# A change to a kernel

A Trainium2 kernel in raw Bass. Each change is traced through the code before it is run; then its result is given, and at the end why.

## The inputs

The reference program's inputs, by name, type and shape:

~~~text
x: float32 [10000, 512]
src: int32 [5000]
dst: int32 [5000]
edge_attr_64: float32 [5000, 64]
L0_gnn_W_e: float32 [64, 512]
L0_gnn_b_e: float32 [512]
L0_gnn_W1: float32 [512, 1024]
L0_gnn_b1: float32 [1024]
L0_gnn_g1: float32 [1024]
L0_gnn_beta1: float32 [1024]
L0_gnn_W2: float32 [1024, 512]
L0_gnn_b2: float32 [512]
L0_gnn_g2: float32 [512]
L0_gnn_beta2: float32 [512]
L0_gnn_eps: float32 []
L0_ffn_controller: float32 [512, 16, 4]
L0_ffn_f1: float32 [512, 16, 4, 32]
L0_ffn_f2: float32 [16, 4, 32, 512]
~~~

## The kernel

This version passes the check below. Parts that the changes do not touch are left out, as marked.

~~~python
import numpy as np
import concourse.bass as bass
from concourse import mybir
from contextlib import ExitStack
F32 = mybir.dt.float32
F32R = mybir.dt.float32r
I32 = mybir.dt.int32
ALU = mybir.AluOpType
ACT = mybir.ActivationFunctionType
AX = mybir.AxisListType
N, H = 10000, 512
E, ED = 5000, 64
P = 128
KH = H // P
F = 2 * H
KF = F // P
EPS = 1e-5
EP, ET = 125, 40
EW = 4
EN = ET // EW
# ... lines 21 to 26 left out
SUB = 4
RT = CW // SUB
GT = 16
NE, NS, FF = 16, 4, 32
ES = NE * NS
GB = P // GT
TB = 8
BW = TB * P
# ... lines 35 to 40 stand in the diff
    eng.wait_ge(*met)
    for sem, value in found:
        eng.wait_ge(sem, value)
def edge_aggregate(nc, sem, psum, ident, x, src, dst, edge_attr, W_e, b_e, agg, W1, w1, vectors, vec, w2):
    with ExitStack() as ctx:
        def sb(name, shape, dt=F32):
            return ctx.enter_context(nc.sbuf_tensor(name, shape, dt))
        zeros = sb("zeros", [P, ZC])
        web = sb("web", [ED + 1, H])
        before = sb("before", [P, EW * EP])
        trash, mhalf = sb("trash", [P, EW]), sb("mhalf_e", [P, EW])
        scol, dcol = sb("scol", [P, ET], I32), sb("dcol", [P, ET], I32)
        ea = sb("ea", [EP, ET, ED])
# ... lines 54 to 56 left out
        eaT = sb("eaT", [ED + 1, 2, EW * EP])
        xg = sb("xg", [P, XW * EW, H])
        st, mv = sb("est", [P, ET, 6]), sb("emv", [P, ET, 2])
        ve, rs, nb = sb("eve", [P, ET]), sb("ers", [P, ET]), sb("enb", [P, ET])
        sel = [[sb(f"sel{i}_{j}", [P, (j + 1) * EP], F32R) for j in range(EW)] for i in range(3)]
# ... lines 62 to 68 stand in the diff
        lds, ldd, lde = sem("src_loaded"), sem("dst_loaded"), sem("attr_loaded")
        gat = [sem(f"rows_gathered{i}") for i in range(XW)]
        sca = sem("rows_added")
        zr, dcf, drp, sl, ct = sem("zeros_ready"), sem("dstf"), sem("dst_row_psum"), sem("sel_ready"), sem("cnt_ready")
        aw, gn, ix = sem("away_ready"), sem("gone_ready"), sem("idx_ready")
        bst, bag, vpe, rst, nbr = sem("estats"), sem("emeanvar"), sem("evar_eps"), sem("erstd"), sem("emean_rstd")
        prr, msr, mhr, mlr = sem("pre_ready"), sem("msg_ready"), sem("msg_hi_ready"), sem("msg_lo_ready")
        tpr, etr, emr, cpr, cbr = sem("ea_transposed"), sem("eaT_ready"), sem("emb_ready"), sem("comb_psum"), sem("comb_ready")
# ... lines 77 to 84 left out
        with nc.Block() as block:
            @block.sync
            def _(sp):
                sp.wait_ge(const, 2)
                sp.dma_start(scol[0:EP, :], src.rearrange("(p i) -> p i", i=ET)).then_inc(lds, 16)
                sp.dma_start(dcol[0:EP, :], dst.rearrange("(p i) -> p i", i=ET)).then_inc(ldd, 16)
                attr = edge_attr.rearrange("(p i) d -> p i d", i=ET)
                for p0, p1 in ((0, EP // 16 * 16), (EP // 16 * 16, EP)):
                    sp.dma_start(ea[p0:p1, :, :], attr[p0:p1]).then_inc(lde, 16)
                sp.dma_start(web[0:ED, :], W_e).then_inc(wld, 16)
                sp.dma_start(web[ED:ED + 1, :], b_e.rearrange("(a n) -> a n", a=1)).then_inc(wld, 16)
# ... lines 96 to 106 left out
                sp.dma_start(vec["eps"][:, :], vectors["eps"].rearrange("(a n) -> a n", a=1).to_broadcast([P, 1]))\
                    .then_inc(vld, 16)
                sp.wait_ge(vld, 16 * len(vec))
                sp.wait_ge(sca, 16 * ET)
            @block.scalar
            def _(act):
                def attributes(w):
# ... lines 114 to 120 stand in the diff
                        act.wait_ge(prr, t + 1)
                        nc.scalar.activation(xg[0:EP, s, :], xg[0:EP, s, :], ACT.Relu, bias=nb[0:EP, t:t + 1]).then_inc(msr, 1)
                        act.wait_ge(msr, t + 1)
                        if w >= 2:
                            act.wait_ge(cpr, EW * (w - 1))
                        nc.scalar.activation(mhi[0:EP, t % (2 * EW), :], xg[0:EP, s, :], ACT.Copy).then_inc(mhr, 1)
                def collect(w):
                    if w >= 2:
# ... lines 129 to 142 stand in the diff
            def _(pool):
                nc.gpsimd.memset(scol[:, :], 0).then_inc(const, 1)
                nc.gpsimd.iota(dcol[:, :].rearrange("p (w i) -> p w i", i=EW), pattern=[[0, EN], [P, EW]], base=N,
                               channel_multiplier=1).then_inc(const, 1)
                nc.gpsimd.memset(before[:, :], 1.0).then_inc(const, 1)
                pool.wait_ge(const, 3)
                nc.gpsimd.affine_select(out=before[:, :], in_=before[:, :], compare_op=ALU.is_gt, fill=0.0,
                                        base=(EW - 1) * EP, pattern=[[-1, EW * EP]], channel_multiplier=1).then_inc(const, 1)
# ... lines 151 to 154 left out
                nc.gpsimd.memset(eaT[ED:ED + 1, :, :], 1.0).then_inc(const, 1)
# ... lines 156 to 166 left out
                def root(w):
                    a, b = w * EW, (w + 1) * EW
                    pool.wait_ge(vpe, w + 1)
                    nc.gpsimd.tensor_tensor(rs[0:EP, a:b], ve[0:EP, a:b], mhalf[0:EP, :], ALU.pow).then_inc(rst, 1)
                def scatter(w):
# ... lines 172 to 174 left out
                    for t in window(w):
                        pool.wait_ge(cbr, t + 1)
                        nc.gpsimd.indirect_dma_start(
                            out=agg, out_offset=bass.IndirectOffsetOnAxis(ap=idx[:, t:t + 1], axis=0),
                            in_=comb[:, t % (2 * EW), :], in_offset=None, compute_op=ALU.add).then_inc(sca, 16)
# ... lines 180 to 193 left out
            def _(dve):
                nc.vector.memset(zeros[:, :], 0.0).then_inc(zr, 1)
                nc.vector.memset(comb[:, :, :], 0.0).then_inc(zr, 1)
# ... lines 197 to 201 left out
                def matches(w):
                    a, b = w * EW, (w + 1) * EW
                    dve.wait_ge(drp, w + 1)
                    if w >= 3:
                        dve.wait_ge(cpr, EW * (w - 2))
                    for t in window(w):
                        i = t % EW
                        nc.vector.tensor_scalar(sel[w % 3][i][0:EP, :], drow[0:EP, 0:(i + 1) * EP],
                                                dcolf[0:EP, t:t + 1], None, ALU.is_equal).then_inc(sl, 1)
                    nc.vector.tensor_tensor(away[:, a:b], trash[:, :], dcolf[:, a:b], ALU.subtract).then_inc(aw, 1)
                    for t in window(w):
                        i = t % EW
                        dve.wait_ge(sl, t + 1)
                        nc.vector.tensor_tensor_reduce(out=scr[i][0:EP, :], in0=sel[w % 3][i][0:EP, :].bitcast(F32),
                                                       in1=before[0:EP, (EW - 1 - i) * EP:EW * EP], scale=1.0, scalar=0.0,
                                                       op0=ALU.mult, op1=ALU.max, accum_out=cnt[0:EP, t:t + 1]).then_inc(ct, 1)
                    dve.wait_ge(aw, w + 1)
                    dve.wait_ge(ct, b)
                    nc.vector.tensor_tensor(gone[:, a:b], away[:, a:b], cnt[:, a:b], ALU.mult).then_inc(gn, 1)
                    dve.wait_ge(gn, w + 1)
                    nc.vector.tensor_tensor(idx[:, a:b], gone[:, a:b], dcolf[:, a:b], ALU.add).then_inc(ix, 1)
                def statistics(w):
                    a, b = w * EW, (w + 1) * EW
                    dve.wait_ge(gat[w % XW], 16 * EW * (w // XW + 1))
                    for t in window(w):
                        nc.vector.bn_stats(st[0:EP, t, :], xg[0:EP, slot(t), :]).then_inc(bst, 1)
                    for t in window(w):
                        dve.wait_ge(bst, t + 1)
                        nc.vector.bn_aggr(mv[0:EP, t, :], st[0:EP, t, :]).then_inc(bag, 1)
                    dve.wait_ge(bag, b)
                    nc.vector.tensor_scalar_add(ve[0:EP, a:b], mv[0:EP, a:b, 1], EPS).then_inc(vpe, 1)
                def combine(w):
                    a, b = w * EW, (w + 1) * EW
                    dve.wait_ge(rst, w + 1)
                    nc.vector.scalar_tensor_tensor(out=nb[0:EP, a:b], in0=mv[0:EP, a:b, 0], scalar=-1.0, in1=rs[0:EP, a:b],
                                                   op0=ALU.mult, op1=ALU.mult).then_inc(nbr, 1)
                    dve.wait_ge(nbr, w + 1)
# ... lines 239 to 245 stand in the diff
                    for t in window(w):
                        dve.wait_ge(mhr, t + 1)
# ... lines 248 to 262 stand in the diff
                dve.wait_ge(w1l, KH)
# ... lines 264 to 274 stand in the diff
                        pe.wait_ge(sl, EW * w)
                    for t in window(w):
                        j = t % EW
                        last = nc.tensor.transpose(drow[0:EP, j * EP:(j + 1) * EP], dcolf[0:EP, t:t + 1].to_broadcast([EP, EP]),
                                                   ident[0:EP, 0:EP])
                    last.then_inc(drp, 1)
                def embed(w):
# ... lines 282 to 302 stand in the diff
                spread(0)
                pe.wait_ge(lde, 32)
# ... lines 305 to 318 stand in the diff
    dve.wait_ge(hi_done, k + 1)
    nc_v.tensor_tensor(lo[:, k, :], whole[:, k, :], hi[:, k, :].bitcast(F32), ALU.subtract).then_inc(lo_done, 1)
def product(nc, out, w_hi, w_lo, a_hi, a_lo, chunks, m, ready=None):
    cols = slice(m * P, (m + 1) * P)
    for k in range(chunks):
# ... lines 324 to 327 left out
        last = nc.tensor.matmul(out, w_lo[:, k, cols], a_hi[:, k, :], start=False, stop=(k == chunks - 1))
    return last
def gnn_up(nc, sem, psum, ident, mhalf, x, agg, w1, vec, h1T, stats1, W2, w2):
    with ExitStack() as ctx:
        def sb(name, shape, dt=F32):
            return ctx.enter_context(nc.sbuf_tensor(name, shape, dt))
# ... lines 334 to 340 left out
        ve, rs, rse = sb("ve", [P, SUB]), sb("rs", [P, SUB]), sb("rse", [P, SUB])
# ... lines 342 to 344 left out
        tb, mb = psum[0:KH], psum[4:8]
# ... lines 346 to 357 left out
        def chunks(eng, body):
# ... lines 359 to 364 left out
        def static(c, least):
            return isinstance(c, int) and c < least
        with nc.Block() as block:
            @block.sync
            def _(sp):
                def load(c, b):
                    if not static(c, 2):
                        sp.wait_ge(hrd, (c - 1) * SUB)
                    for table, to, done in ((x, xt, ldx), (agg, at, lda)):
                        rows = table[span(c), :].rearrange("(j p) h -> p j h", p=RT)
                        for p0, p1 in ((0, RT // 16 * 16), (RT // 16 * 16, RT)):
                            sp.dma_start(to[b][p0:p1, :, :], rows[p0:p1]).then_inc(done[b], 16)
# ... lines 377 to 400 left out
            def _(pool):
                def root(c, b):
                    pool.wait_ge(vpe, c + 1)
                    nc.gpsimd.tensor_tensor(rs[0:RT, :], ve[0:RT, :], mhalf[0:RT, 0:SUB], ALU.pow).then_inc(rst, 1)
# ... lines 405 to 491 left out
            def _(pe):
                def turn(c, b):
                    if static(c, 1):
                        for j in range(SUB):
                            pe.wait_ge(hrd, j + 1)
                            for k in range(KH):
                                last = nc.tensor.transpose(tb[k][:, j * RT:(j + 1) * RT],
# ... lines 499 to 504 left out
                    for k in range(KH):
                        for j in range(SUB):
                            last = nc.tensor.transpose(tb[k][:, j * RT:(j + 1) * RT], ht[0:RT, j, k * P:(k + 1) * P],
# ... lines 508 to 535 left out
def gnn_down(nc, sem, psum, mhalf, h1T, vec, w2, h2T, stats1, stats2):
    with ExitStack() as ctx:
        def sb(name, shape, dt=F32):
            return ctx.enter_context(nc.sbuf_tensor(name, shape, dt))
        whi, wlo = w2["hi"], w2["lo"]
        b2c, gc, bc = vec["b2"], vec["g1"], vec["beta1"]
        mv, ve, rs = sb("mv1", [P, KF, 2]), sb("ve1", [P, KF]), sb("rs1", [P, KF])
# ... lines 543 to 558 left out
        def static(c, least):
            return isinstance(c, int) and c < least
        def chunks(eng, body):
# ... lines 562 to 568 left out
        with nc.Block() as block:
# ... lines 570 to 623 left out
            def _(act):
                act.wait_ge(nrm[5], 1)
                def nonlinear(c, b):
# ... lines 627 to 630 left out
                    for k in range(KF):
# ... lines 632 to 638 left out
                        nc.scalar.activation(ahi[b][:, k, :], aw[:, k, :], ACT.Copy).then_inc(hir, 1)
                def evict(c, b):
# ... lines 641 to 643 left out
                    for m in range(KH):
                        act.wait_ge(mmr, c * KH + m + 1)
                        nc.scalar.activation(h2o[b][:, m, :], psum[(4 * b + m)][:, 0:CW], ACT.Identity,
# ... lines 647 to 657 left out
            def _(pe):
                def multiply(c, b):
                    if not static(c, 1):
                        pe.wait_ge(lor, (c + 1) * KF)
                    for m in range(KH):
                        if not static(c, 2):
                            pe.wait_ge(evr, (c - 2) * KH + m + 1)
                        part = (lambda k: pe.wait_ge(lor, k + 1)) if static(c, 1) and m == 0 else None
                        product(nc, psum[4 * b + m][:, 0:CW], whi, wlo, ahi[b], alo[b], KF, m, part).then_inc(mmr, 1)
                chunks(pe, multiply)
def mixture(nc, sem, psum, ident, mhalf, x, h2T, x1d, vec, controller, f1, f2, out, stats2):
    with ExitStack() as ctx:
        def sb(name, shape, dt=F32):
            return ctx.enter_context(nc.sbuf_tensor(name, shape, dt))
        f1s = sb("f1s", [P, KH, ES * FF])
        f2s = sb("f2s", [P, NE, H])
        cts = sb("controller_s", [P, KH, 2 * ES])
        yT = sb("yT", [P, KH, ES, TB * GB])
        ibd = sb("inner_bd", [P, NE, TB, NS, GB])
# ... lines 677 to 684 left out
        ve, rs = sb("vex", [P, 1]), sb("rsx", [P, 1])
        xn = sb("xn2", [P, H])
        xhi = [sb(f"xn2_hi{i}", [P, H], F32R) for i in range(2)]
        xlo = [sb(f"xn2_lo{i}", [P, H], F32R) for i in range(2)]
# ... lines 689 to 695 stand in the diff
        x1b = [sb(f"x1_back{i}", [P, H]) for i in range(2)]
        rep = sb("rep", [P, QB * P], F32R)
        eye = sb("eye", [P, ES], F32R)
        repf = x1b[0]
# ... lines 700 to 707 stand in the diff
        cst, cstv = sem("ffn_const"), sem("ffn_const_v")
        ldh = [sem(f"h2_loaded{i}") for i in range(2)]
        ldx = [sem(f"x_loaded{i}") for i in range(2)]
        x1s = [sem(f"x1_stored{i}") for i in range(2)]
# ... lines 712 to 715 left out
        xnr, xhr, xlr, t2, xTr = sem("xn2_ready"), sem("xn2_hi_r"), sem("xn2_lo_r"), sem("xn2_transposed"), sem("xn2T_ready")
        pnr = sem("perm_new_ready")
        lgp, lgr, mxr, pTr = sem("logits_psum"), sem("logits_ready"), sem("max_ready"), sem("permT_ready")
        ptp, pbr, yp, yr = sem("perm_transposed"), sem("perm_bd_ready"), sem("y_psum"), sem("y_ready")
        inp, inv, ina = sem("inner_psum"), sem("inner_ready_v"), sem("inner_ready_a")
        rp, rr, ip, ihr, ilr = sem("r_psum"), sem("r_ready"), sem("inter_psum"), sem("inter_hi_r"), sem("inter_lo_r")
        fp, otr = sem("final_psum"), sem("out_ready")
        CONSTV = GT + 8
        def static(c, least):
            return isinstance(c, int) and c < least
        def row(k, j):
            if isinstance(k, int) and k * TB + j >= (NB - 1) * TB:
                return N - BW + (k - (NB - 1)) * BW + j * P
# ... lines 729 to 731 left out
        def blocks(eng, body):
            for k in range(NB + 1):
                body(k if k < NB else None, k - 1 if k > 0 else None)
        UNITS = TB * QB
        QE = NE // QB
        def exists(k, j):
            return k is not None and not (isinstance(k, int) and k == NB - 1 and j >= TB)
        def schedule(front, back):
            if front is not None and static(front, 1):
# ... lines 741 to 751 left out
            for m in range(TB):
                new, next_ = exists(front, m + 2), exists(front, m + 1)
                u = m * QB
                if front is not None:
                    yield "spread", m
                if back is not None and m == 0:
# ... lines 758 to 769 left out
                    yield "rows", m
                    yield "inner", 3
                    yield "unit", u + 2
                    yield "low", u + 2
                    if next_:
                        yield "logits", m + 1
# ... lines 776 to 783 stand in the diff
                    yield "unit", u + 1
                    yield "low", u + 1
                    yield "unit", u + 2
# ... lines 787 to 790 left out
                    yield "low", u + 3
                    if new:
                        yield "stats", m + 2
# ... lines 794 to 815 stand in the diff
                    yield "norm", m + 2
                if exists(front, m + 3 + (m + 1) % 2):
                    yield "silu", ((m + 4) // 2, (m % 2) * KH // 2, (m % 2 + 1) * KH // 2)
                if back is not None:
                    yield "final", m
                    yield "result", m
            if front is not None:
                yield "inner", 0
        def relu(op, q, s, *more):
            return op(ibd[32 * s:32 * s + 32, QE * q:QE * q + QE, :, s, :],
                      bD[q % 2][32 * s:32 * s + 32, 0:QE * TB * GB].rearrange("p (e j g) -> p e j g", e=QE, g=GB), *more)
        def unit_of(kb, u):
            return kb * UNITS + u
        def block_of(q, k, kb):
            return k if q == 0 else kb
        with nc.Block() as block:
            @block.sync
            def _(sp):
                def load_weights(i):
                    if i < KH:
                        sp.dma_start(f1s[:, i, :], f1[i * P:(i + 1) * P].rearrange("p e s f -> p (e s f)")).then_inc(wf1, 16)
                    elif i < KH + F2P:
                        es = slice((i - KH) * (NE // F2P), (i - KH + 1) * (NE // F2P))
# ... lines 839 to 864 left out
                def body(k, kb):
# ... lines 866 to 873 left out
                    if k is None:
                        for b in range(2):
                            sp.wait_ge(ots[b], 16 * (TB // 2) * (NB - 1))
# ... lines 877 to 890 left out
                for b in range(2):
                    sp.wait_ge(ots[b], 16 * (TB // 2) * NB)
            @block.gpsimd
            def _(pool):
# ... lines 895 to 897 left out
                nc.gpsimd.iota(pidx[:, :], pattern=[[0, 1]], base=0, channel_multiplier=1).then_inc(cst, 1)
# ... lines 899 to 903 left out
                pool.wait_ge(cstv, 1)
                nc.gpsimd.affine_select(out=repf[:, :], in_=repf[:, :], compare_op=ALU.is_ge, fill=0.0, base=0,
                                        pattern=[[1, QB * P]], channel_multiplier=-GB).then_inc(cst, 1)
                pool.wait_ge(cst, 5)
                nc.gpsimd.affine_select(out=repf[:, :], in_=repf[:, :], compare_op=ALU.is_ge, fill=0.0, base=GB - 1,
                                        pattern=[[-1, QB * P]], channel_multiplier=GB).then_inc(cst, 1)
                def root(k, j):
                    t = k * TB + j
                    pool.wait_ge(vpe, t + 1)
                    nc.gpsimd.tensor_tensor(rs[:, :], ve[:, :], mhalf[:, 0:1], ALU.pow).then_inc(rst, 1)
                def split(k, j):
                    t = k * TB + j
                    free = [] if static(t, 2) else [(yp, (t - 1) * KH)]
                    wait_apart(pool, (cst, 6), (xnr, t + 1), *free)
                    nc.gpsimd.tensor_copy(xhi[j % 2][:, :], xn[:, :]).then_inc(xhr, 1)
                    pool.wait_ge(xhr, t + 1)
                    nc.gpsimd.tensor_tensor(xlo[j % 2][:, :], xn[:, :], xhi[j % 2][:, :].bitcast(F32),
                                            ALU.subtract).then_inc(xlr, 1)
# ... lines 922 to 926 left out
                def body(k, kb):
                    for what, n in schedule(k, kb):
                        if what == "spread" and kb is None:
                            keep(k, n)
                        if what == "rows" and k is not None:
                            keep(k, n)
                        if what == "stats":
                            root(k, n)
                        if what == "norm":
# ... lines 936 to 938 left out
            def _(dve):
                norm_constants(nc, dve, None, gc, bc, stats2, mv2, ve2, rs2, sc, sh, nrm, KH, None)
                nc.vector.memset(repf[:, :], 1.0).then_inc(cstv, 1)
                for t in range(GT):
                    nc.vector.memset(tie[:, t:t + 1], float(np.linspace(0.0, 1e-6, GT, dtype=np.float32)[t])).then_inc(cstv, 1)
# ... lines 944 to 955 stand in the diff
                    t = k * TB + j
                    dve.wait_ge(t1, t + 1)
                    dve.wait_ge(ldx[j % 2], by2(t, j % 2, 16))
                    nc.vector.tensor_tensor(x1[j % 2][:, :], x1[j % 2][:, :], bA[:, :], ALU.add).then_inc(x1r, 1)
                def statistics(k, j):
                    t = k * TB + j
                    dve.wait_ge(x1r, t + 1)
                    nc.vector.bn_stats(st[:, :], x1[j % 2][:, :]).then_inc(bst, 1)
                    wait_apart(dve, (cstv, CONSTV), (bst, t + 1))
                    nc.vector.bn_aggr(mv[:, :], st[:, :]).then_inc(bag, 1)
                    dve.wait_ge(bag, t + 1)
                    nc.vector.tensor_scalar_add(ve[:, :], mv[:, 1:2], EPS).then_inc(vpe, 1)
                def normalize(k, j):
                    t = k * TB + j
                    dve.wait_ge(rst, t + 1)
                    if not static(t, 1):
                        dve.wait_ge(t2, t)
                        dve.wait_ge(xlr, t)
                    nc.vector.tensor_scalar(xn[:, :], x1[j % 2][:, :], mv[:, 0:1], rs[:, 0:1],
                                            ALU.subtract, ALU.mult).then_inc(xnr, 1)
                def select(k, j):
# ... lines 977 to 979 left out
                    nc.vector.tensor_tensor(lg3, bL.rearrange("p (g t) -> p g t", t=GT),
                                            tie[:, :].unsqueeze(1).to_broadcast([P, GB, GT]), ALU.add).then_inc(lgr, 1)
# ... lines 982 to 987 left out
                    nc.vector.tensor_tensor(pn[j % 2][:, :].rearrange("p (g t) -> p g t", t=GT), lg3,
                                            mx[:, :].unsqueeze(2).to_broadcast([P, GB, GT]), ALU.is_equal).then_inc(pnr, 1)
                def spread(k, j):
                    t = k * TB + j
# ... lines 992 to 999 stand in the diff
                    if not static(t, 1):
                        dve.wait_ge(fp, t * QB)
                    nc.vector.tensor_tensor(rbd[:, :, :], bA[:, :].rearrange("p (b t) -> p b t", t=P),
                                            mrt[:, :].unsqueeze(1).to_broadcast([P, QB, P]), ALU.mult).then_inc(rr, 1)
                def inter_low(kb, u):
                    q = unit_of(kb, u)
                    dve.wait_ge(ihr, q + 1)
                    if not static(q, QB):
                        dve.wait_ge(fp, q - QB + 1)
                    nc.vector.tensor_tensor(ilo[u % QB][:, :], bI[u % QB][:, :], ihi[u % QB][:, :].bitcast(F32),
                                            ALU.subtract).then_inc(ilr, 1)
                def result(kb, j):
                    t = kb * TB + j
                    dve.wait_ge(fp, (t + 1) * QB)
                    dve.wait_ge(ldb[j % 2], by2(t, j % 2, 16))
                    nc.vector.tensor_tensor(x1b[j % 2][:, :], bA[:, :], x1b[j % 2][:, :], ALU.add).then_inc(otr, 1)
                def body(k, kb):
                    for what, n in schedule(k, kb):
                        if what == "turn_g":
                            new_tile(k, n)
                        if what == "stats":
                            statistics(k, n)
                        if what == "norm":
                            normalize(k, n)
                        if what == "select":
                            select(k, n)
                        if what == "spread":
                            spread(k, n)
                        if what == "low":
                            inter_low(kb, n)
                        if what == "rows":
                            back_rows(kb, n)
                        if what == "result":
                            result(kb, n)
                        if what == "inner":
                            dve.wait_ge(inp, block_of(n, k, kb) * QB + n + 1)
                            for s in range(0, NS, 2):
                                relu(nc.vector.tensor_scalar_max, n, s, 0.0).then_inc(inv, 1)
                blocks(dve, body)
            @block.scalar
            def _(act):
                act.wait_ge(nrm[5], 1)
                def nonlinear(k, p, c0, c1):
                    pair = k * (TB // 2) + p
                    act.wait_ge(ldh[p % 2], by2(pair, p % 2, 16))
# ... lines 1045 to 1067 stand in the diff
                            if not static(q, QB):
                                act.wait_ge(fp, q - QB + 1)
                            nc.scalar.activation(ihi[n % QB][:, :], bI[n % QB][:, :], ACT.Copy).then_inc(ihr, 1)
                        if what == "turn_x":
# ... lines 1072 to 1075 left out
                            nc.scalar.activation(xT[:, :, :], bB[:, :].rearrange("p (k n) -> p k n", n=P),
                                                 ACT.Copy).then_inc(xTr, 1)
                        if what == "inner":
                            act.wait_ge(inp, block_of(n, k, kb) * QB + n + 1)
                            for s in range(1, NS, 2):
                                relu(nc.scalar.activation, n, s, ACT.Relu).then_inc(ina, 1)
                blocks(act, body)
            @block.tensor
            def _(pe):
                def turn_g(k, kb, j):
# ... lines 1086 to 1089 left out
                    if kb is not None and not (static(kb, 1) and j == 2):
                        pe.wait_ge(otr, kb * TB + j - 2)
                    for c in range(KH):
                        last = nc.tensor.transpose(bA[:, c * P:(c + 1) * P],
                                                   h2[(j // 2) % 2][:, c, (j % 2) * P:(j % 2 + 1) * P], ident[:, :])
                    last.then_inc(t1, 1)
                def turn_x(k, j):
                    t = k * TB + j
                    pe.wait_ge(xnr, t + 1)
                    if not static(t, 1):
                        pe.wait_ge(pbr, t)
                    for c in range(KH):
                        last = nc.tensor.transpose(bB[:, c * P:(c + 1) * P], xn[:, c * P:(c + 1) * P], ident[:, :])
                    last.then_inc(t2, 1)
                def logits(k, j):
                    t = k * TB + j
                    pe.wait_ge(xTr, t + 1)
                    if static(t, 1):
                        pe.wait_ge(wctl, 32)
                        pe.wait_ge(cstv, CONSTV)
                    for c in range(KH):
                        last = nc.tensor.matmul(bL, cts[:, c, :], xT[:, c, :], start=(c == 0), stop=(c == KH - 1))
                    last.then_inc(lgp, 1)
                def turn_p(k, j):
# ... lines 1114 to 1135 stand in the diff
                    if not static(kb * TB + j, 1):
                        pe.wait_ge(otr, kb * TB + j)
                    pe.wait_ge(pTr, kb * TB + j + 1)
                    for b in range(QB):
# ... lines 1140 to 1147 stand in the diff
                        pe.wait_ge(inv, (kb * QB + b + 1) * 2)
                        pe.wait_ge(ina, (kb * QB + b + 1) * 2)
                    if not static(q, QB):
                        pe.wait_ge(ilr, q - QB + 1)
                    for i in range(NS):
                        e = QE * b + i
                        last = nc.tensor.matmul(bI[b][32 * i:32 * i + 32, :],
                                                ibd[:, e, j, :, :].rearrange("p s g -> p (s g)"), f2s[:, e, :],
                                                start=True, stop=True)
                    last.then_inc(ip, 1)
                def final(kb, j):
                    pe.wait_ge(rr, kb * TB + j + 1)
                    for b in range(QB):
                        pe.wait_ge(ilr, unit_of(kb, j * QB + b) + 1)
                        nc.tensor.matmul(bA[:, :], rbd[:, b, :], ihi[b][:, :], start=(b == 0), stop=False)
                        nc.tensor.matmul(bA[:, :], rbd[:, b, :], ilo[b][:, :], start=False, stop=(b == QB - 1))\
                            .then_inc(fp, 1)
                def inner(k, q):
                    if q == 0:
                        if static(k, 1):
                            pe.wait_ge(wf1, 16 * KH)
                        pe.wait_ge(yr, (k + 1) * TB * KH)
                    else:
                        if q >= 2:
                            pe.wait_ge(inv, (k * QB + q - 1) * 2)
                            pe.wait_ge(ina, (k * QB + q - 1) * 2)
                    for e in range(QE * q, QE * q + QE):
                        for c in range(KH):
                            for s in range(NS):
                                es = e * NS + s
                                last = nc.tensor.matmul(
                                    bD[q % 2][32 * s:32 * s + 32, (e % QE) * 64:(e % QE) * 64 + 64],
                                    f1s[:, c, es * FF:(es + 1) * FF], yT[:, c, es, :],
                                    start=(c == 0), stop=(c == KH - 1))
                    last.then_inc(inp, 1)
                def body(k, kb):
                    for what, n in schedule(k, kb):
                        if what == "turn_g":
                            turn_g(k, kb, n)
                        if what == "turn_x":
                            turn_x(k, n)
                        if what == "logits":
# ... lines 1190 to 1203 stand in the diff
                            inner(block_of(n, k, kb), n)
                blocks(pe, body)
def gnn_mixture(nc, x, src, dst, edge_attr, W_e, b_e, W1, b1, g1, beta1, W2, b2, g2, beta2, eps,
                controller, f1, f2, out):
# ... lines 1208 to 1210 left out
    x1d = nc.dram_tensor("x1", [NB * BW, H], F32, kind="Internal").ap()
    with ExitStack() as ctx:
        psum = [ctx.enter_context(nc.psum_tensor(f"bank{i}", [P, 512], F32)) for i in range(8)]
        ident = ctx.enter_context(nc.sbuf_tensor("ident", [P, P], F32))
        mhalf = ctx.enter_context(nc.sbuf_tensor("mhalf", [P, KF], F32))
        stats2 = ctx.enter_context(nc.sbuf_tensor("stats2", [P, KH, NCH * 6], F32))
        def sem(name):
            return ctx.enter_context(nc.semaphore(name))
# ... lines 1219 to 1222 left out
        with nc.Block() as block:
            @block.gpsimd
            def _(pool):
                nc.gpsimd.memset(ident[:, :], 0.0).then_inc(identity, 1)
                pool.wait_ge(identity, 1)
                nc.gpsimd.affine_select(out=ident[:, :], in_=ident[:, :], compare_op=ALU.not_equal, fill=1.0,
# ... lines 1229 to 1235 left out
        with nc.sbuf_tensor("stats1", [P, KF, NCH * 6], F32) as stats1, ExitStack() as second:
            def split_buffers(ctx, name, chunks, width):
                return {part: ctx.enter_context(nc.sbuf_tensor(f"{name}_{part}", [P, chunks, width], F32R))
                        for part in ("hi", "lo")}
            w2 = split_buffers(second, "w2", KF, H)
            with ExitStack() as first:
# ... lines 1242 to 1245 left out
                edge_aggregate(nc, sem, psum, ident, x, src, dst, edge_attr, W_e, b_e, agg, W1, w1, vectors, vec, w2)
                gnn_up(nc, sem, psum, ident, mhalf, x, agg, w1, vec, h1T, stats1, W2, w2)
            gnn_down(nc, sem, psum, mhalf, h1T, vec, w2, h2T, stats1, stats2)
        mixture(nc, sem, psum, ident, mhalf, x, h2T, x1d, vec, controller, f1, f2, out, stats2)
# ... lines 1250 to 1267 left out
~~~

## The check

Each version is built for the chip and then run in the instruction-level simulator with its race detector on. The run must end, and the outputs must be finite and agree with the reference within bounds. A version can fail by a data race, a semaphore race, a deadlock, NaN or inf, wrong values, a read of memory that it has not written, or a refusal by the build. The simulator fills memory that was never written with NaN and refuses most reads of bytes that still belong to an earlier tile. The race detector takes semaphore waits and drains, with what follows from them, as order. Queue order serves between TensorE's matmuls and transposes, except in the row-tile case below; on another engine it does not order a compute instruction's write after an earlier compute instruction's read, whatever the distance. It also counts as data races, when nothing orders them, two engines on one PSUM bank and 32-partition quadrant, reads included; two matmuls from different row tiles of one tiling mode into one bank and quadrant; and two Pool instructions in which different Q7 cores both read or both write the same 16 partitions, the cores being counted from each operand's start partition. A wait on an engine's compute instruction covers its earlier compute instructions. Most reads of SBUF or PSUM bytes last written under another tensor's name are refused, padding included.

## Change 1, to the kernel above

~~~diff
--- before.py
+++ after.py
@@ -35,6 +35,8 @@
 NB = -(-N // BW)
 F2P = 4
 QB = ES // GT
+GH = GB // 2
+HP = P // 2
 UB = 3
 def wait_apart(eng, met, *waits):
     found = [(sem, value if isinstance(value, int) else eng.to_reg(value)) for sem, value in waits]
@@ -62,7 +64,7 @@
         scr = [sb(f"scr{j}", [P, (j + 1) * EP]) for j in range(EW)]
         comb = sb("comb", [P, 2 * EW, H])
         mhi, mlo = w2["hi"], w2["lo"]
-        tp, emb, drow, cps = psum[0:2], psum[2:4], psum[4], psum[5:8]
+        tp, drow, emb, cps = psum[0], psum[1], psum[2:6], psum[6:8]
         wld, const = sem("edge_w_loaded"), sem("edge_const")
         zeroed = [sem(f"zeroed{i}") for i in range(ZQ)]
         vld, w1ld, w1h, w1l = sem("vectors_loaded"), sem("w1_loaded"), sem("w1_hi_done"), sem("w1_lo_done")
@@ -114,7 +116,7 @@
                     act.wait_ge(tpr, w + 1)
                     if w >= 2:
                         act.wait_ge(emr, EW * (w - 1))
-                    nc.scalar.activation(eaT[0:ED, w % 2, :], tp[w % 2][0:ED, 0:EW * EP], ACT.Copy).then_inc(etr, 1)
+                    nc.scalar.activation(eaT[0:ED, w % 2, :], tp[0:ED, 0:EW * EP], ACT.Copy).then_inc(etr, 1)
                 def messages(w):
                     for t in window(w):
                         s = slot(t)
@@ -129,14 +131,14 @@
                         act.wait_ge(sca, 16 * EW * (w - 1))
                     for t in window(w):
                         act.wait_ge(cpr, t + 1)
-                        nc.scalar.activation(comb[0:EP, t % (2 * EW), :], cps[t % 3][0:EP, :], ACT.Copy).then_inc(cbr, 1)
+                        nc.scalar.activation(comb[0:EP, t % (2 * EW), :], cps[t % 2][0:EP, :], ACT.Copy).then_inc(cbr, 1)
                 act.wait_ge(const, CONST)
                 attributes(0)
                 for w in range(EN):
+                    if w >= 1:
+                        collect(w - 1)
                     if w + 1 < EN:
                         attributes(w + 1)
-                    if w >= 1:
-                        collect(w - 1)
                     messages(w)
                 collect(EN - 1)
             @block.gpsimd
@@ -239,7 +241,7 @@
                     for t in window(w):
                         dve.wait_ge(emr, t + 1)
                         nc.vector.scalar_tensor_tensor(out=xg[0:EP, slot(t), :], in0=xg[0:EP, slot(t), :],
-                                                       scalar=rs[0:EP, t:t + 1], in1=emb[t % 2][0:EP, :],
+                                                       scalar=rs[0:EP, t:t + 1], in1=emb[t % EW][0:EP, :],
                                                        op0=ALU.mult, op1=ALU.add).then_inc(prr, 1)
                     if w >= 2:
                         dve.wait_ge(cpr, EW * (w - 1))
@@ -248,15 +250,17 @@
                         nc.vector.tensor_tensor(mlo[0:EP, t % (2 * EW), :], xg[0:EP, slot(t), :],
                                                 mhi[0:EP, t % (2 * EW), :].bitcast(F32), ALU.subtract).then_inc(mlr, 1)
                 matches(0)
+                matches(1)
                 statistics(0)
                 statistics(1)
-                statistics(2)
                 for w in range(EN):
-                    if w + 1 < EN:
-                        matches(w + 1)
                     combine(w)
+                    if w == 0:
+                        statistics(2)
                     if w + 3 < EN:
                         statistics(w + 3)
+                    if w + 2 < EN:
+                        matches(w + 2)
                 dve.wait_ge(w1ld, 16)
                 for k in range(KH):
                     split_weight(nc.vector, w1["whole"], w1["hi"], w1["lo"], w1h, w1l, k)
@@ -264,11 +268,11 @@
             @block.tensor
             def _(pe):
                 def turn(w):
-                    if w >= 2:
-                        pe.wait_ge(etr, w - 1)
+                    if w >= 1:
+                        pe.wait_ge(etr, w)
                     for t in window(w):
                         j = t % EW
-                        last = nc.tensor.transpose(tp[w % 2][0:ED, j * EP:(j + 1) * EP], ea[:, t, :], ident[0:EP, 0:EP])
+                        last = nc.tensor.transpose(tp[0:ED, j * EP:(j + 1) * EP], ea[:, t, :], ident[0:EP, 0:EP])
                     last.then_inc(tpr, 1)
                 def spread(w):
                     if w >= 1:
@@ -282,21 +286,21 @@
                     pe.wait_ge(etr, w + 1)
                     for t in window(w):
                         j = t % EW
-                        if t >= 2:
-                            pe.wait_ge(prr, t - 1)
-                        nc.tensor.matmul(emb[t % 2][0:EP, :], eaT[:, w % 2, j * EP:(j + 1) * EP], web[:, :],
+                        if t >= EW:
+                            pe.wait_ge(prr, t - EW + 1)
+                        nc.tensor.matmul(emb[t % EW][0:EP, :], eaT[:, w % 2, j * EP:(j + 1) * EP], web[:, :],
                                          start=True, stop=True).then_inc(emr, 1)
                 def add_up(w):
                     pe.wait_ge(mlr, EW * (w + 1))
                     for t in window(w):
                         j = t % EW
-                        if t >= 3:
-                            pe.wait_ge(cbr, t - 2)
+                        if t >= 2:
+                            pe.wait_ge(cbr, t - 1)
                         for i in range(j, EW):
                             s = (w % 2) * EW + i
                             pick = sel[w % 3][i][0:EP, j * EP:(j + 1) * EP]
-                            nc.tensor.matmul(cps[t % 3][0:EP, :], pick, mhi[0:EP, s, :], start=(i == j), stop=False)
-                            last = nc.tensor.matmul(cps[t % 3][0:EP, :], pick, mlo[0:EP, s, :], start=False,
+                            nc.tensor.matmul(cps[t % 2][0:EP, :], pick, mhi[0:EP, s, :], start=(i == j), stop=False)
+                            last = nc.tensor.matmul(cps[t % 2][0:EP, :], pick, mlo[0:EP, s, :], start=False,
                                                     stop=(i == EW - 1))
                         last.then_inc(cpr, 1)
                 pe.wait_ge(dcf, 1)
@@ -305,14 +309,15 @@
                 turn(0)
                 pe.wait_ge(wld, 32)
                 pe.wait_ge(const, CONST)
+                spread(1)
+                embed(0)
                 for w in range(EN):
+                    if w + 2 < EN:
+                        spread(w + 2)
                     if w + 1 < EN:
-                        spread(w + 1)
                         turn(w + 1)
-                    if w >= 1:
-                        add_up(w - 1)
-                    embed(w)
-                add_up(EN - 1)
+                        embed(w + 1)
+                    add_up(w)
 def split_weight(dve, whole, hi, lo, hi_done, lo_done, k):
     nc_v = dve
     nc_v.tensor_copy(hi[:, k, :], whole[:, k, :]).then_inc(hi_done, 1)
@@ -689,7 +694,7 @@
         xT = sb("xn2_T", [P, KH, P])
         lg, mx = sb("logits", [P, P]), sb("logits_max", [P, GB])
         tie = sb("tie", [P, GT])
-        pbd = sb("perm_bd", [P, ES, GB], F32R)
+        pbd = sb("perm_bd", [P, ES, GH], F32R)
         rbd = sb("back_bd", [P, QB, P], F32R)
         ihi = [sb(f"inter_hi{i}", [P, H], F32R) for i in range(QB)]
         ilo = [sb(f"inter_lo{i}", [P, H], F32R) for i in range(QB)]
@@ -700,8 +705,9 @@
         pidx, pq = sb("pidx", [P, 1], I32), sb("pq", [P, 2], I32)
         pqf = sb("pqf", [P, 2])
         gid, tgid = sb("gid", [P, GB]), x1b[1][:, 0:P]
-        mtg, mrt = sb("mask_token_group", [P, GB]), sb("mask_row_token", [P, P])
+        mtg, mrt = sb("mask_token_group", [P, GH]), sb("mask_row_token", [P, P])
         bA, bB, bD, bI = psum[0], psum[1], psum[2:4], psum[4:8]
+        bY = [bD, bI[0:2]]
         bL, bP = bB[:, 0:P], bB[:, 0:ES]
         wctl, wf1, wf2 = sem("controller_loaded"), sem("f1_loaded"), sem("f2_loaded")
         nrm = [sem(n) for n in ("h2_agg", "h2_var_eps", "h2_rstd", "scale2_ready", "mean_scaled2", "shift2_ready")]
@@ -776,8 +782,7 @@
                     yield "unit", u + 3
                     yield "low", u + 3
                     if front is not None:
-                        yield "sum_a", m
-                        yield "sum_b", m
+                        yield "sums", m
                 elif back is not None:
                     yield "unit", u
                     yield "low", u
@@ -794,22 +799,19 @@
                     if next_:
                         yield "turn_x", m + 1
                     if front is not None:
-                        yield "sum_a", m
+                        yield "sums", m
                     yield "rows", m
                     if next_:
                         yield "logits", m + 1
-                    if front is not None:
-                        yield "sum_b", m
                 else:
                     if new:
                         yield "turn_g", m + 2
                         yield "stats", m + 2
                     if next_:
                         yield "turn_x", m + 1
-                    yield "sum_a", m
+                    yield "sums", m
                     if next_:
                         yield "logits", m + 1
-                    yield "sum_b", m
                 if next_:
                     yield "select", m + 1
                 if new:
@@ -944,12 +946,12 @@
                 nc.vector.tensor_copy(eye[:, :], ident[:, 0:ES]).then_inc(cstv, 1)
                 dve.wait_ge(cst, 6)
                 nc.vector.tensor_copy(rep[:, :], repf[:, :]).then_inc(cstv, 1)
-                nc.vector.tensor_scalar(pq[:, 0:1], pidx[:, :], 4, None, ALU.logical_shift_right).then_inc(cstv, 1)
+                nc.vector.tensor_scalar(pq[:, 0:1], pidx[:, :], 4, GH - 1, ALU.logical_shift_right, ALU.bitwise_and).then_inc(cstv, 1)
                 nc.vector.tensor_scalar(pq[:, 1:2], pidx[:, :], GB - 1, None, ALU.bitwise_and).then_inc(cstv, 1)
                 dve.wait_ge(cstv, GT + 5)
                 nc.vector.tensor_copy(pqf[:, :], pq[:, :]).then_inc(cstv, 1)
                 dve.wait_ge(cstv, GT + 6)
-                nc.vector.tensor_scalar(mtg[:, :], gid[:, :], pqf[:, 0:1], None, ALU.is_equal).then_inc(cstv, 1)
+                nc.vector.tensor_scalar(mtg[:, :], gid[:, 0:GH], pqf[:, 0:1], None, ALU.is_equal).then_inc(cstv, 1)
                 nc.vector.tensor_scalar(mrt[:, :], tgid[:, :], pqf[:, 1:2], None, ALU.is_equal).then_inc(cstv, 1)
                 dve.wait_ge(cstv, CONSTV)
                 def new_tile(k, j):
@@ -992,8 +994,8 @@
                     dve.wait_ge(ptp, t + 1)
                     if not static(t, 1):
                         dve.wait_ge(yp, t * KH)
-                    nc.vector.tensor_tensor(pbd[:, :, :], bP.unsqueeze(2).to_broadcast([P, ES, GB]),
-                                            mtg[:, :].unsqueeze(1).to_broadcast([P, ES, GB]), ALU.mult).then_inc(pbr, 1)
+                    nc.vector.tensor_tensor(pbd[:, :, :], bP.unsqueeze(2).to_broadcast([P, ES, GH]),
+                                            mtg[:, :].unsqueeze(1).to_broadcast([P, ES, GH]), ALU.mult).then_inc(pbr, 1)
                 def back_rows(kb, j):
                     t = kb * TB + j
                     dve.wait_ge(rp, t + 1)
@@ -1045,23 +1047,21 @@
                     for c in range(c0, c1):
                         nc.scalar.activation(h2[p % 2][:, c, :], h2[p % 2][:, c, :], ACT.Silu, bias=sh[:, c:c + 1],
                                              scale=sc[:, c:c + 1]).then_inc(gr, 1)
-                def to_yT(k, j, c):
-                    t = k * TB + j
-                    act.wait_ge(yp, t * KH + c + 1)
-                    nc.scalar.activation(yT[:, c, :, j * GB:(j + 1) * GB],
-                                         bD[c % 2][:, :].rearrange("p (e g) -> p e g", g=GB), ACT.Copy).then_inc(yr, 1)
+                def to_yT(k, j, c, r):
+                    t = k * TB + j
+                    act.wait_ge(yp, t * KH + c + r + 1)
+                    nc.scalar.activation(yT[:, c:c + 2, :, j * GB + r * GH:j * GB + (r + 1) * GH],
+                                         bY[c // 2][r][:, :].rearrange("p (c e g) -> p c e g", c=2, g=GH), ACT.Copy).then_inc(yr, 1)
                 def body(k, kb):
                     for what, n in schedule(k, kb):
                         if what == "silu":
                             nonlinear(k, *n)
-                        if what == "sum_a":
+                        if what == "sums":
                             if n == 0 and not static(k, 1):
                                 act.wait_ge(inp, k * QB)
-                            to_yT(k, n, 0)
-                            to_yT(k, n, 1)
-                        if what == "sum_b":
-                            to_yT(k, n, 2)
-                            to_yT(k, n, 3)
+                            for c in range(0, KH, 2):
+                                for r in range(2):
+                                    to_yT(k, n, c, r)
                         if what == "unit":
                             q = unit_of(kb, n)
                             act.wait_ge(ip, q + 1)
@@ -1114,22 +1114,29 @@
                     t = k * TB + j
                     pe.wait_ge(pnr, t + 1)
                     nc.tensor.matmul(bP, pn[j % 2][:, :], eye[:, :], start=True, stop=True).then_inc(ptp, 1)
-                def sums(k, j, chunks):
-                    t = k * TB + j
-                    if chunks[0] == 0:
-                        pe.wait_ge(pbr, t + 1)
-                        pe.wait_ge(xlr, t + 1)
-                        if j == 0 and not static(k, 1):
-                            pe.wait_ge(inv, k * QB * 2)
-                            pe.wait_ge(ina, k * QB * 2)
-                    for c in chunks:
-                        q = t * KH + c
-                        if not static(q, 2):
-                            pe.wait_ge(yr, q - 1)
-                        o = bD[c % 2][:, :]
-                        r = pbd[:, :, :].rearrange("p e g -> p (e g)")
-                        nc.tensor.matmul(o, xhi[j % 2][:, c * P:(c + 1) * P], r, start=True, stop=False)
-                        nc.tensor.matmul(o, xlo[j % 2][:, c * P:(c + 1) * P], r, start=False, stop=True).then_inc(yp, 1)
+                def sums(k, kb, j):
+                    t = k * TB + j
+                    pe.wait_ge(pbr, t + 1)
+                    pe.wait_ge(xlr, t + 1)
+                    if j == 0 and not static(k, 1):
+                        pe.wait_ge(inv, k * QB * 2)
+                        pe.wait_ge(ina, k * QB * 2)
+                    if not static(t, 1):
+                        pe.wait_ge(yr, t * KH)
+                    for h in range(2):
+                        if h and kb is not None:
+                            pe.wait_ge(ilr, unit_of(kb, j * QB + 1) + 1)
+                        done = {}
+                        for c in (2 * h, 2 * h + 1):
+                            for part in (xhi, xlo):
+                                for r in range(2):
+                                    rows = slice(r * HP, (r + 1) * HP)
+                                    done[r] = nc.tensor.matmul(
+                                        bY[h][r][:, (c % 2) * HP * GH:(c % 2 + 1) * HP * GH],
+                                        part[j % 2][rows, c * P:(c + 1) * P],
+                                        pbd[rows, :, :].rearrange("p e g -> p (e g)"), start=part is xhi, stop=part is xlo)
+                        for r in range(2):
+                            done[r].then_inc(yp, 1)
                 def rows(k, kb, j):
                     if exists(k, j + 2):
                         pe.wait_ge(x1r, k * TB + j + 3)
@@ -1140,8 +1147,10 @@
                         last = nc.tensor.matmul(bA[:, b * P:(b + 1) * P], rep[:, b * P:(b + 1) * P], pT[:, j, :],
                                                 start=True, stop=True)
                     last.then_inc(rp, 1)
-                def inter(kb, u):
+                def inter(k, kb, u):
                     j, b, q = u // QB, u % QB, unit_of(kb, u)
+                    if b < 2:
+                        pe.wait_ge(yr, (k * TB + j if k is not None else NB * TB) * KH)
                     if static(kb, 1) and u == 0:
                         pe.wait_ge(wf2, 16 * F2P)
                     if j == 0:
@@ -1190,14 +1199,12 @@
                             logits(k, n)
                         if what == "spread":
                             turn_p(k, n)
-                        if what == "sum_a":
-                            sums(k, n, (0, 1))
-                        if what == "sum_b":
-                            sums(k, n, (2, 3))
+                        if what == "sums":
+                            sums(k, kb, n)
                         if what == "rows":
                             rows(k, kb, n)
                         if what == "unit":
-                            inter(kb, n)
+                            inter(k, kb, n)
                         if what == "final":
                             final(kb, n)
                         if what == "inner":
~~~

### Trace

1. Hunks in order.
 - Constants: GH = 4, HP = 64.
 - Edge banks: `tp` is bank 0, `drow` bank 1, `emb` banks 2-5, `cps` banks 6-7.
 - ACT: eaT is read from the single `tp`; collect uses `cps[t % 2]` and moves before `attributes(w + 1)`.
 - DVE: combine reads `emb[t % EW]`; matches(1) comes up front, statistics(2) after combine(0), matches(w + 2) at the end of each trip.
 - PE: new waits in turn, embed and add_up; new loop order.
 - Mixture: `pbd` and `mtg` are halved, `bY` = banks [[2,3],[4,5]], and sum_a/sum_b merge into "sums".
 - `pq` gains a bitwise_and and `mtg` reads `gid[:, 0:GH]`.
 - `to_yT` takes (c, r). `sums` uses 64-row matmuls in four banks with a wait on `ilr`. `inter` gains a wait on `yr`.

2. Edge bank reuse.
 - tp: turn(w) waits `etr >= w`, so the ACT copy of window w-1 has finished. w=1 waits 1 and w=9 waits 9.
 - drow: spread(w) keeps `sl >= EW*w`. spread(2) waits 8, all eight tensor_scalar reads of matches 0 and 1. Only those read drow.
 - emb: embed tile t waits `prr >= t-3`. Tile 4 waits 1 (tile 0 consumed) and tile 39 waits 36 (tile 35). Both use bank slot t%4.
 - cps: tile t waits `cbr >= t-1`. Tile 2 waits 1 (tile 0 copied) and tile 39 waits 38 (tile 37). The slot parity agrees.
 - Engines therefore meet in no bank without a wait between them.

3. Edge SBUF reuse.
 - eaT[w%2]: attributes(w) waits `emr >= EW*(w-1)`, embeds through w-2. Embedding a window earlier on PE does not weaken this.
 - sel[w%3]: matches(3), issued in DVE trip 1, waits cpr 4, which is add_up(0). matches(9), in trip 7, waits cpr 28, which is add_up(6). Both are right.
 - mhi/mlo: their waits on cpr are unchanged and count windows.
 - comb: collect still waits on sca.

4. Can the new edge order deadlock? First trips:
 - PE does spread(0), turn(0), spread(1) (sl 4 from matches(0)) and embed(0) (etr 1). DVE's matches(1) needs drp 2 from spread(1), which comes after waits on dcf, loads, constants and sl 4 only.
 - PE trip 0: spread(2) needs sl 8. turn(1) needs etr 1. embed(1) needs etr 2, from attributes(1) in ACT trip 0, and prr 1..4 from combine(0). combine(0) needs rst 1, emr 4 and then messages(0), which follows attributes(1).
 - add_up(0) needs mlr 4; its tile 2 needs cbr 1, from collect(0) at the start of ACT trip 1, which now depends only on cpr. It closes.

5. Middle trip w=4.
 - PE spread(6) needs sl 24, matches(5), in DVE trip 3. matches(5) needs drp 6 (spread(5), PE trip 3) and cpr 12 (add_up(2)).
 - embed(5) needs etr 6, from attributes(5) in ACT trip 4, behind collect(3). collect(3) needs add_up(3), PE trip 3, already issued. embed(5) also needs prr through 20, combine(4).
 - add_up(4) needs mlr 20, so messages(4), ACT trip 4.
 - At w=9 neither spread nor turn is issued; add_up(9) waits mlr 40, given by combine(9).

6. Pool's edge loop is left out; does its order still suffice? Before the change, add_up(w) stood behind spread(w+2), hence matches(w+1), hence statistics(w+2). Now spread(w+2) again needs matches(w+1), which follows statistics(w+2) in DVE trip w-1. The gather dependency is the same. statistics(2) now follows combine(0), which takes from Pool only gather 0 and root(0). A Pool stop at root(2) holds up nothing combine(0) needs. add_up(w) newly follows embed(w+1), but its prr counts come from combine(w), already required by mlr. add_up(w) needs no root(w+1). Nothing in the printed lines makes a cycle.

7. Mask values. `pq[:, 0:1]` becomes (p>>4)&3, both int bit operations on int32, so raw-bit mode keeps them exact. Row 64 gives 0 and row 127 gives 3. `gid` formerly matched p>>4 in 0..7; its fill is left out, and columns 0:4 should hold 0..3. cstv counts stay 1+16+1+1+2+1+1+1 = 24 = CONSTV.

8. Values and shapes in sums. Half r sums tokens 64r..64r+63, and column (c%2)*256 + e*4 + g holds group 4r+g. `to_yT` writes `yT[:, c:c+2, :, j*8+4r : j*8+4r+4]` from a `(c e g)` view with 2*64*4 = 512 columns. For c=2, r=1 the bank is bY[1][1] = 5, the one PE wrote at h=1, r=1. All groups 0..7 are covered. The operands are K=64, M=128, N=256: xhi rows and pbd rows both start at partition 0 or 64, legal row tiles.

9. Accumulation bits. The Trainium skill's PSUM page says a first_mm clears the bits of the whole bank over its quadrants. Bank 2 receives xhi c0 (start), xlo c0 (stop), then xhi c1 (start), xlo c1. The c0 group is finished before c1 clears, and its data stays. Bank 3 likewise, for r=1. No group is broken.

10. Row tiles. Do two row tiles meet in one bank? r=0 goes only to banks 2 and 4, r=1 only to 3 and 5. Against full-row matmuls queue order may not serve. Inner to sums in banks 2-3 goes through `inv` and `ina`. Sums to inner 0 goes through `yr >= (k+1)*32`, and inner 1 follows that wait. Inter to sums in banks 4-5 waits `ilr >= unit+1`. Sums to inter waits `yr`. All four handovers are semaphores.

11. Does `ilr` cover the ACT read of bI? inter_low waits `ihr >= q+1` before the subtraction that increments ilr. Thus ilr for unit 1 carries ACT's copy and DVE's read of units 0 and 1. Banks 6 and 7 are not written by sums. In block 0 kb is None and no unit has run.

12. Counts of yp and yr. Each gets four per tile. Tile 0 waits yp 1, 2, 3, 4; tile 79 waits 317..320. inter(k=1, j=0) waits yr 32, and with k None waits 320, the total. sums(t) waits yr 4t. Could yp 1 be met by r=1's increment instead of r=0's? They are issued r=0 first. The Trainium skill's TensorE page says concurrent tiles' matmuls start and end in program order, so the first increment is r=0's.

13. Mixture deadlock. PE sums(m) comes after units u..u+3 and their lows in both back branches. ACT has unit copies before its sums, DVE has lows before its next select. unit u of tile m+1 waits yr of tile m, which ACT copied earlier in its own order. logits(m+1) now follows all of sums(m); it needs xTr from ACT's turn_x, which is ahead of ACT's sums. DVE's select waits on logits but no `low` of tile m is behind it. Closed.

14. Other reuse. pbd: spread waits `yp >= t*KH`, all eight pairs of matmuls of the previous tile. xhi/xlo: split waits yp 4(t-1), tiles through t-2. yT at n=0 waits `inp >= k*QB`. SBUF only shrinks.

15. Weighing. No fault was found. The riskiest new access is the 64-row matmul into banks 4 and 5, shared with inter; `pe.wait_ge(ilr, unit_of(kb, j * QB + 1) + 1)` and the `yr` wait in inter close it. What remains is the ordering of the two row tiles' yp increments and Pool's unseen edge loop. The forecast is a pass.

Verdict before the run: it passes the check (chance of passing: 82 in 100).

### Result

The version passed the check. It also gave the right result on a Trainium2 chip.

## Why change 1 passed

A near version deadlocked:

~~~text
DeadlockException: Deadlock detected!
simulate(): machine quiescent with 45 timeline(s) still parked — deadlock:
  core 0 I-1421: parked on SemWait { wait: SyncWait { sync_type: semaphore, id: 139, ant_name: Some("comb_ready"), wait_mode: sem_ge_imm, wait_value: Some(1), wait_reg: None }, receive_overhead_ns: 29 }
  core 0 I-163: parked on SemWait { wait: SyncWait { sync_type: semaphore, id: 135, ant_name: Some("ea_transposed"), wait_mode: sem_ge_imm, wait_value: Some(3), wait_reg: None }, receive_overhead_ns: 4 }
  core 0 I-1805: parked on SemWait { wait: SyncWait { sync_type: semaphore, id: 117, ant_name: Some("rows_added"), wait_mode: sem_ge_imm, wa
~~~

From that version to this one:

~~~diff
--- before.py
+++ after.py
@@ -136,8 +136,8 @@
                 attributes(0)
                 for w in range(EN):
+                    if w >= 1:
+                        collect(w - 1)
                     if w + 1 < EN:
                         attributes(w + 1)
-                    if w >= 1:
-                        collect(w - 1)
                     messages(w)
                 collect(EN - 1)
@@ -310,8 +310,10 @@
                 pe.wait_ge(wld, 32)
                 pe.wait_ge(const, CONST)
+                spread(1)
                 embed(0)
                 for w in range(EN):
+                    if w + 2 < EN:
+                        spread(w + 2)
                     if w + 1 < EN:
-                        spread(w + 1)
                         turn(w + 1)
                         embed(w + 1)
~~~

The near version broke in the edge phase. PE now runs `add_up(w)` at the end of trip w, with `cps` cut to two banks. Tile 2 of `add_up(0)` therefore waits `pe.wait_ge(cbr, t - 1)`, that is `comb_ready` 1. Only `collect(0)` on ACT raises it.

In the near version, ACT trip 1 ran `attributes(2)` before `collect(0)`. `attributes(2)` waits `tpr` 3 from `turn(2)`, and `turn(2)` stands in PE trip 1, behind `add_up(0)`. The message shows both ends: one timeline parked on `comb_ready` 1, another on `ea_transposed` 3. The third printed wait, on `rows_added`, is likely a consequence.

The line that breaks the cycle is `collect(w - 1)` placed ahead of `attributes(w + 1)`. `collect(0)` then needs only `cpr` 1 and 2 to let tiles 2 and 3 go on, and PE reaches `turn(2)`.

The earlier `spread` calls differ too, but the message names no wait of theirs. The printed waits show no cycle without them; that variant was not run.

The original kernel kept `attributes` first safely: `turn(w + 1)` stood before `add_up(w - 1)`. The rule is in-order issue on each engine with blocking semaphore waits. It comes from the code and the message.

The trace in hindsight. Step 4 decided it: tile 2 "needs cbr 1, from collect(0) at the start of ACT trip 1, which now depends only on cpr". Step 5 is right that in trip 4 `collect(3)` needs only an `add_up(3)` already issued on PE, but it leaves out the wait of `collect(3)` on `sca`.

Step 6 is false at w = 0. It says matches(w+1) "follows statistics(w+2) in DVE trip w-1" and "The gather dependency is the same". `matches(1)` now stands before all statistics, so `spread(2)` needs no gather; the dependency got weaker there. The words hold for w from 1 to 7. Step 6 is also wrong that `combine(0)` takes from Pool "only gather 0 and root(0)": it stands behind `statistics(1)` on DVE, which waits on gather 1.

Step 13's "logits(m+1) now follows all of sums(m)" is false in the branch for a back block at m = 0: there `yield "logits", m + 1` stands before units u + 3 and `sums`, as it did before the change. This does no harm.

Step 6 also rested on left-out Pool lines, and steps 7 and 13 partly on the left-out `gid` fill and schedule lines. The pass settles these for the simulator. Step 12's order of `yp` increments rests on the TensorE page. The reported right chip result is separate evidence. Step 15 ranks banks 4 and 5 riskiest and leaves out the edge cycle.

To carry over. When a PE stage is moved ahead of later stages and its PSUM ring is shortened, trace whether the copy that frees its banks sits on ACT behind a wait for a PE stage now issued later. Do this for the first trip in which the ring wraps.
